# A change to a kernel

A Trainium2 kernel in raw Bass. Each change is traced through the code before it is run; then its result is given, and at the end why.

## The inputs

From the reference program:

~~~python
kernel_name = 'mk_adaln_d1_jaxref_r8_2db6c0'
_drawn_inputs = setup_inputs
def setup_inputs(seed: int=0):
    np.random.seed(seed)
    _w = jnp.asarray
    def _L0_attn_setup():
        import jax, jax.numpy as jnp
        import numpy as np
        BH = 32
        BW = 32
        key = jax.random.key(seed)
        k1, k2, k3, k4 = jax.random.split(key, 4)
        B, S, K, N = (2, 256, 512, 512)
        data = jax.random.normal(k1, (B, S, K), dtype=jnp.float32)
        weight = jax.random.normal(k2, (N, K), dtype=jnp.float32) * 0.02
        bias = jax.random.normal(k3, (N,), dtype=jnp.float32) * 0.02
        Nb, Kb = (N // BH, K // BW)
        block_on = jax.random.uniform(k4, (Nb, Kb)) < 0.3
        mask = jnp.repeat(jnp.repeat(block_on, BH, axis=0), BW, axis=1).astype(jnp.int32)
        return {'data': data, 'mask': mask, 'weight': weight, 'bias': bias}
    _L0_attn_in = _L0_attn_setup()
    def _L0_ffn_setup():
        import jax, jax.numpy as jnp
        import numpy as np
        DIM = 512
        HID = 1376
        R = 16
        SCALING = 32.0 / 16.0
        def _lora_linear(x, w, a, b):
            base = jnp.einsum('bsd,od->bso', x, w)
            low = jnp.einsum('bsr,or->bso', jnp.einsum('bsd,rd->bsr', x, a), b)
            return base + low * SCALING
        key = jax.random.key(seed)
        ks = jax.random.split(key, 10)
        s_in = 1.0 / np.sqrt(DIM)
        s_hid = 1.0 / np.sqrt(HID)
        return {'x': jax.random.normal(ks[0], (4, 256, DIM), jnp.float32), 'w1': jax.random.normal(ks[1], (HID, DIM), jnp.float32) * s_in, 'w3': jax.random.normal(ks[2], (HID, DIM), jnp.float32) * s_in, 'w2': jax.random.normal(ks[3], (DIM, HID), jnp.float32) * s_hid, 'lora_A1': jax.random.normal(ks[4], (R, DIM), jnp.float32) * s_in, 'lora_B1': jax.random.normal(ks[5], (HID, R), jnp.float32) * 0.02, 'lora_A3': jax.random.normal(ks[6], (R, DIM), jnp.float32) * s_in, 'lora_B3': jax.random.normal(ks[7], (HID, R), jnp.float32) * 0.02, 'lora_A2': jax.random.normal(ks[8], (R, HID), jnp.float32) * s_hid, 'lora_B2': jax.random.normal(ks[9], (DIM, R), jnp.float32) * 0.02}
    _L0_ffn_in = _L0_ffn_setup()
    _L0_c = _w((lambda *s: np.random.randn(*s).astype(np.float32) * 0.05)(2, 512))
    _L0_wmod = _w((lambda *s: np.random.randn(*s).astype(np.float32) * 0.05)(512, 6 * 512) * 512 ** (-0.5))
    _d = {'L0_attn_data': _L0_attn_in['data'], 'L0_attn_mask': _L0_attn_in['mask'], 'L0_attn_weight': _L0_attn_in['weight'], 'L0_attn_bias': _L0_attn_in['bias'], 'L0_ffn_w1': _L0_ffn_in['w1'], 'L0_ffn_w3': _L0_ffn_in['w3'], 'L0_ffn_w2': _L0_ffn_in['w2'], 'L0_ffn_lora_A1': _L0_ffn_in['lora_A1'], 'L0_ffn_lora_B1': _L0_ffn_in['lora_B1'], 'L0_ffn_lora_A3': _L0_ffn_in['lora_A3'], 'L0_ffn_lora_B3': _L0_ffn_in['lora_B3'], 'L0_ffn_lora_A2': _L0_ffn_in['lora_A2'], 'L0_ffn_lora_B2': _L0_ffn_in['lora_B2'], 'L0_c': _L0_c, 'L0_wmod': _L0_wmod}
    _x0 = _d['L0_attn_data']
    _d['L0_attn_data'] = jax.random.normal(jax.random.fold_in(jax.random.key(seed), 1), (2, 512, 512), dtype=_x0.dtype)
    del _x0
    return _d
def setup_inputs(seed=0):
    import zlib
    import numpy as np
    out = dict(_drawn_inputs(seed))
    spreads = {}
    factors = {'L0_attn_bias': 8.0}
    for name, (base, spread) in spreads.items():
        noise = np.random.default_rng([zlib.crc32(name.encode()), seed]).standard_normal(out[name].shape)
        drawn = base * np.exp(spread * noise) if base else spread * noise
        out[name] = jnp.asarray(drawn.astype(out[name].dtype))
    for name, factor in factors.items():
        out[name] = (out[name] * factor).astype(out[name].dtype)
    return out
~~~

## The kernel

This version passes the check below. Parts that the changes do not touch are left out, as marked.

~~~python
from contextlib import ExitStack
import numpy as np
import concourse.bass as bass
from concourse import mybir
P = 128
ALU = mybir.AluOpType
ACT = mybir.ActivationFunctionType
AX = mybir.AxisListType
F32 = mybir.dt.float32
F32R = mybir.dt.float32r
I32 = mybir.dt.int32
B, S, D, HID, R = 2, 512, 512, 1376, 16
# ... lines 13 to 16 left out
KT = D // P
T = S // P
TILES = B * T
NORMS = 2 * TILES
HT = -(-HID // P)
WIDTH = [min(P, HID - j * P) for j in range(HT)]
NB = D // BLOCK
# ... lines 24 to 30 stand in the diff
A2_COLS = -(-HT // 2) * P
LORA_B2, LORA_B13 = 0, 2 * D
LORA_A13 = LORA_B13 + HID
LORA_A2 = LORA_A13 + D
LORA_COLS = LORA_A2 + A2_COLS
LORA_EARLY = 3
LORA_CUTS = [(LORA_B13, LORA_B13 + 2 * P), (LORA_A13, LORA_A2 + P), (LORA_B2, LORA_B13),
             (LORA_B13 + 2 * P, LORA_A13), (LORA_A2 + P, LORA_COLS)]
LORA_A = (1, 4)
# ... lines 40 to 55 stand in the diff
        jobs += MERGES[3 * (s + 1):3 * (s + 2)]
        if s in STEP_TURN:
            jobs.append(("turn", STEP_TURN[s]))
# ... lines 59 to 65 stand in the diff
    with ExitStack() as ctx:
        def sb(name, shape, dt=F32, at=ctx):
            return at.enter_context(nc.sbuf_tensor(name, shape, dt))
        def sem(name):
            return ctx.enter_context(nc.semaphore(name))
        xt = sb("xt", [P, B, T, D])
        ht_hi = [sb(f"ht_hi{b}", [P, KT, S], F32R) for b in range(B)]
        ht_lo = [sb(f"ht_lo{b}", [P, KT, S], F32R) for b in range(B)]
        work = sb("work", [P, T, D])
# ... lines 75 to 82 left out
        shift = sb("shift", [P, 2, KT, B])
        one_plus = sb("one_plus", [P, 2, KT, B])
        stats = sb("stats", [P, 2, 6])
# ... lines 86 to 92 stand in the diff
                up_hi.append(sb(f"w13_hi{j}", [P, KT, 2, WIDTH[j]], F32R, at))
                up_lo.append(sb(f"w13_lo{j}", [P, KT, 2, WIDTH[j]], F32R, at))
                down_hi.append(sb(f"w2_hi{j}", [P, D], F32R, at))
# ... lines 96 to 98 left out
        with ExitStack() as early:
            mask_sb = sb("mask_sb", [P, KT, D], I32, at=early)
# ... lines 101 to 107 stand in the diff
            gates_a = sb("gates_a", [P, P], at=early)
            gate_abs = sb("gate_abs", [P, P], at=early)
            wmod_sb = sb("wmod_sb", [P, KT, 6 * D], at=early)
            wa_hi = [sb(f"wa_hi{k}", [P, D], F32R, at=early) for k in range(KT)]
            wa_lo = [sb(f"wa_lo{k}", [P, D], F32R, at=early) for k in range(KT)]
# ... lines 113 to 131 stand in the diff
        wa_loaded = [sem(f"wa_loaded{k}") for k in range(KT)]
        wmod_a_loaded = [sem(f"wmod_a_loaded{h}") for h in range(2)]
        wmod_ga_loaded = sem("wmod_ga_loaded")
        wmod_f_loaded = sem("wmod_f_loaded")
        wmod_gf_loaded = sem("wmod_gf_loaded")
# ... lines 137 to 142 stand in the diff
        bias_ready = sem("bias_ready")
        ones_ready = sem("ones_ready")
        half_on_ready = sem("half_on_ready")
# ... lines 146 to 151 left out
        wa_high_ready = sem("wa_high_ready")
        wa_ready = sem("wa_ready")
# ... lines 154 to 160 left out
        gates_ready = sem("gates_ready")
        spread_out = sem("spread_out")
        gate_row_ready = sem("gate_row_ready")
        gate_row_loaded = [sem(f"gate_row_loaded{b}") for b in range(B)]
        stats_ready = sem("stats_ready")
        moments_ready = sem("moments_ready")
# ... lines 167 to 169 left out
        centre_ready = sem("centre_ready")
        normed = sem("normed")
        normed_by_act = sem("normed_by_act")
        turned = sem("turned")
        h_ready = sem("h_ready")
# ... lines 175 to 197 left out
        def f32(ap):
            return ap.bitcast(F32)
        def weight_parts(r):
            j, n = divmod(r, 3)
            if n < 2:
                half = slice(n * KT // 2, (n + 1) * KT // 2)
# ... lines 204 to 206 left out
        def lora_place(n):
            start = sum(hi - lo for lo, hi in LORA_CUTS[n // LORA_EARLY * LORA_EARLY:n])
            return lora_raw[:, start:start + LORA_CUTS[n][1] - LORA_CUTS[n][0]]
# ... lines 210 to 216 stand in the diff
            return acc[0] if k else side[0]
        def mod_bank(second):
            return up_a if second else up_b
        def merge_bank(r):
            return side[r] if r < FIRST_MERGES else side[SIDE[("merge", r)] % 2]
# ... lines 222 to 224 left out
        def x1_done(n):
            by_pool = sum(m in X1_POOL for m in range(n + 1))
            return (x1_by_pool, by_pool) if n in X1_POOL else (x1_by_dve, n + 1 - by_pool)
# ... lines 228 to 234 left out
        def _(sp):
            def load_x(b):
                for t in range(T):
                    sp.dma_start(xt[:, b, t], x_rows[b, :, t]).then_inc(x_loaded[b][t], 16)
            def load_attention(k):
                sp.dma_start(mask_sb[:, k], mask[:, k]).then_inc(mask_loaded[k], 16)
                sp.dma_start(wa[:, k], weight[:, k]).then_inc(wa_loaded[k], 16)
            def load_lora(n):
                lo, hi = LORA_CUTS[n]
                if n == LORA_EARLY:
                    sp.wait_ge(parts_ready, LORA_EARLY)
                sp.dma_start(lora_place(n), lora[:, lo:hi]).then_inc(lora_loaded[n], 16)
            def load_mod(lo, hi, loaded, ks=slice(0, KT)):
                sp.dma_start(wmod_sb[:, ks, lo * D:hi * D], wmod_rows[:, ks, lo * D:hi * D]).then_inc(loaded, 16)
            load_x(0)
            load_mod(SHIFT_A, GATE_A, wmod_a_loaded[0], slice(0, KT // 2))
            sp.dma_start(mask_sb[:, 0], mask[:, 0]).then_inc(mask_loaded[0], 16)
            load_mod(SHIFT_A, GATE_A, wmod_a_loaded[1], slice(KT // 2, KT))
# ... lines 253 to 260 stand in the diff
            for r in range(3 * HT):
                if r == 2:
                    load_mod(GATE_F, GATE_F + 1, wmod_gf_loaded)
                    load_lora(2)
                elif r == 4:
                    for n in range(LORA_EARLY, len(LORA_CUTS)):
# ... lines 267 to 269 left out
                sp.dma_start(raw[:, r % SLOTS], ffn[r]).then_inc(raw_loaded[r % SLOTS], 16)
            for b in range(B):
                sp.wait_ge(*((down_gated, T) if b else (gates_ready, 2)))
                for q in range(KT):
                    row = q * QUAD + b
                    sp.dma_start(gate_row[:, q * P:(q + 1) * P],
                                 gates_f[row:row + 1].unsqueeze(1).broadcast_to([1, P, P])
                                 ).then_inc(gate_row_loaded[b], 16)
            for n in range(TILES):
                sp.wait_ge(*x2_done(n))
                sp.dma_start(out_rows[n // T, :, n % T], xt[:, n // T, n % T]).then_inc(stored, 16)
# ... lines 281 to 286 stand in the diff
            def root(n, count):
                pool.wait_ge(moments_ready, n + count)
                at = slice(n, n + count)
                nc.gpsimd.tensor_scalar(rstd[:, at], moments[:, at, 1], EPS, None, ALU.add
                                        ).then_inc(variance_ready, count)
                pool.wait_ge(variance_ready, n + count)
                nc.gpsimd.tensor_tensor(rstd[:, at], rstd[:, at], exponent[:, 0:count], ALU.pow
                                        ).then_inc(rstd_ready, count)
            def low(q):
                i, k = divmod(q, KT)
                b, _ = PASSES[i]
                pool.wait_ge(high_ready, q + 1)
                if q < CHUNKS:
                    pool.wait_ge(h_ready, q + 1)
                    src, tile = hbuf[:, q % 2], (slice(None), k)
                else:
                    src = work[:, k].rearrange("p (k s) -> p k s", k=KT)
                    tile = (slice(None), slice(None), slice(k * P, (k + 1) * P))
                nc.gpsimd.tensor_tensor(ht_lo[b][tile], src, f32(ht_hi[b][tile]), ALU.subtract
                                        ).then_inc(low_by_pool, 1)
            def spread(j):
                w = WIDTH[j]
                pool.wait_ge(parts_ready, 1 if j < 2 else len(LORA_CUTS))
                pool.wait_ge(half_on_ready, 1)
                if j:
                    pool.wait_ge(merge_out, 3 * (j - 1) + 2)
                for n in range(2):
                    nc.gpsimd.tensor_scalar(b13[:, n, 0:w],
                                            f32(parts[:, LORA_B13 + j * P:LORA_B13 + j * P + w]),
                                            half_on[:, n:n + 1], None, ALU.mult).then_inc(b13_ready, 1)
            def add_x1(n):
                b, t = divmod(n, T)
                pool.wait_ge(attn_gated, n + 1)
                nc.gpsimd.tensor_tensor(xt[:, b, t], mid[n % T], xt[:, b, t], ALU.add).then_inc(x1_by_pool, 1)
            def add_x2(n):
# ... lines 322 to 351 stand in the diff
                    add_x1(n)
            spread(2)
            spread(3)
            root(3 * T, 2)
            root(3 * T + 2, 2)
            spread(4)
            spread(5)
            low(12)
            spread(6)
            low(13)
            spread(7)
            low(14)
            spread(8)
            low(15)
            spread(9)
            spread(10)
            for n in range(TILES):
                if n in X2_POOL:
# ... lines 370 to 397 stand in the diff
                b, second = PASSES[i]
                return shift[:, second, k, b:b + 1], one_plus[:, second, k, b:b + 1]
            def high(q):
                i, k = divmod(q, KT)
                b, second = PASSES[i]
                act.wait_ge(turned, q + 1)
                if second:
                    act.wait_ge(attn_out, T * (b + 1))
                act.wait_ge(cols_ready, 1 + second)
                bias_col, scale = columns_of(q)
                nc.scalar.activation(ht_hi[b][:, k], turn_bank(q)[:], ACT.Identity, bias=bias_col, scale=scale
                                     ).then_inc(high_ready, 1)
            def whole(q):
# ... lines 411 to 414 left out
                nc.scalar.activation(hbuf[:, q % 2], turn_bank(q)[:], ACT.Identity, bias=bias_col, scale=scale
                                     ).then_inc(h_ready, 1)
            def modulate_tile(t):
                b, second = PASSES[3]
                act.wait_ge(turned, CHUNKS + t + 1)
                act.wait_ge(cols_ready, 2)
                src = side[SIDE[("turn", t)] % 2]
                for k in range(KT):
                    last = nc.scalar.activation(
                        work[:, t, k * P:(k + 1) * P], src[:, k * P:(k + 1) * P], ACT.Identity,
                        bias=shift[:, second, k, b:b + 1], scale=one_plus[:, second, k, b:b + 1])
                last.then_inc(h_ready, 1)
                act.wait_ge(h_ready, CHUNKS + t + 1)
                act.wait_ge(attn_out, TILES)
                nc.scalar.activation(ht_hi[b][:, :, t * P:(t + 1) * P], work[:, t].rearrange("p (k s) -> p k s", k=KT),
                                     ACT.Copy).then_inc(high_ready, 1)
            def weight_high(r):
                act.wait_ge(merged, r + 1)
                src, dst, _ = weight_parts(r)
                nc.scalar.activation(dst, src, ACT.Copy).then_inc(w_high_ready, 1)
            def gate_size(n):
                act.wait_ge(gate_out, n + 1)
                if n:
                    act.wait_ge(gates_ready, 1)
                nc.scalar.activation(gate_abs[:], gate_rows_out(n), ACT.Abs, scale=2.0
                                     ).then_inc(gate_abs_ready, 1)
            def gate_copy(b):
                act.wait_ge(spread_out, b + 1)
                act.wait_ge(block_on_ready, KT)
                nc.scalar.activation(gate_row_a[b], acc[2 + b][:], ACT.Copy).then_inc(gate_row_ready, 1)
            def lora_high(n):
                lo, hi = LORA_CUTS[n]
                act.wait_ge(lora_loaded[n], 16)
                nc.scalar.activation(parts[:, lo:hi], lora_place(n), ACT.Copy).then_inc(parts_high_ready, 1)
            def masked_weight_high(k):
                act.wait_ge(wa_masked, k + 1)
# ... lines 451 to 456 stand in the diff
            whole(0)
            masked_weight_high(1)
# ... lines 459 to 461 left out
            high(2)
            whole(2)
# ... lines 464 to 487 stand in the diff
            high(9)
            whole(8)
# ... lines 490 to 495 left out
            for n in range(LORA_EARLY, len(LORA_CUTS)):
                lora_high(n)
            for s in range(B * HT):
# ... lines 499 to 503 left out
                nc.scalar.activation(g[0:w], up_a[0:w], ACT.Silu).then_inc(silu_ready, 1)
# ... lines 505 to 508 left out
                nc.scalar.activation(g_hi[s % 2][0:w], g[0:w], ACT.Copy).then_inc(g_high_ready, 1)
                if more:
                    weight_high(3 * (s + 1) + 2)
                if s in STEP_TURN:
                    modulate_tile(STEP_TURN[s])
# ... lines 514 to 519 stand in the diff
                if second:
# ... lines 521 to 531 stand in the diff
                dve.wait_ge(rstd_ready, n + 1)
                if i:
                    dve.wait_ge(turned, KT * i)
                nc.vector.tensor_scalar(work[:, t], xt[:, b, t], moments[:, n, 0:1], rstd[:, n:n + 1],
                                        ALU.subtract, ALU.mult).then_inc(normed, 1)
            def centres(n):
                dve.wait_ge(rstd_ready, n + 2)
                at = slice(n, n + 2)
                nc.vector.scalar_tensor_tensor(centre[:, at], moments[:, at, 0], -1.0, rstd[:, at],
                                               ALU.mult, ALU.mult).then_inc(centre_ready, 2)
            def low(q):
                i, k = divmod(q, KT)
                b, _ = PASSES[i]
                dve.wait_ge(high_ready, q + 1)
                dve.wait_ge(h_ready, q + 1)
                nc.vector.tensor_tensor(ht_lo[b][:, k], hbuf[:, q % 2], f32(ht_hi[b][:, k]), ALU.subtract
                                        ).then_inc(low_by_dve, 1)
            def columns(second):
                dve.wait_ge(cols_out, 1 + second)
                src = up_a[:, second * HALF:(second + 1) * HALF].rearrange("p (c v h b) -> p v h c b", c=2, v=2, h=2)
                nc.vector.tensor_copy(shift[:, second].rearrange("p (h c) b -> p h c b", h=2), src[:, 0, :, :, 0:B])
                nc.vector.tensor_scalar(one_plus[:, second].rearrange("p (h c) b -> p h c b", h=2),
                                        src[:, 1, :, :, 0:B], 1.0, None, ALU.add).then_inc(cols_ready, 1)
# ... lines 555 to 559 left out
            def mask_weight(k):
                blocks = slice(k * NB, (k + 1) * NB)
# ... lines 562 to 564 left out
                dve.wait_ge(block_on_ready, k + 1)
                dve.wait_ge(wa_loaded[k], 16)
# ... lines 567 to 575 stand in the diff
                nc.vector.tensor_scalar(dst[:], gate_rows_out(n), 0.0, -0.5, ALU.is_ge, ALU.add
                                        ).then_inc(gate_sign_ready, 1)
                dve.wait_ge(gate_sign_ready, n + 1)
                nc.vector.scalar_tensor_tensor(dst[:], gate_abs[:], 2 * GATE_MIN, dst[:], ALU.max, ALU.mult
                                               ).then_inc(gates_ready, 1)
            def lora_part(n):
                lo, hi = LORA_CUTS[n]
                keep = KEEP_A if n in LORA_A else KEEP_B
                dve.wait_ge(parts_high_ready, n + 1)
                nc.vector.scalar_tensor_tensor(parts[:, lo:hi], f32(parts[:, lo:hi]), const[:, keep:keep + 1],
                                               lora_place(n), ALU.mult, ALU.add).then_inc(parts_ready, 1)
            def attn_gate(n):
                b, t = divmod(n, T)
                dve.wait_ge(attn_out, n + 1)
                dve.wait_ge(gate_row_ready, b + 1)
# ... lines 591 to 593 left out
            def add_x1(n):
                b, t = divmod(n, T)
                dve.wait_ge(attn_gated, n + 1)
                nc.vector.tensor_tensor(xt[:, b, t], mid[n % T], xt[:, b, t], ALU.add).then_inc(x1_by_dve, 1)
# ... lines 598 to 606 left out
            def weight_low(r):
                src, high, low_part = weight_parts(r)
                dve.wait_ge(w_high_ready, r + 1)
                nc.vector.tensor_tensor(low_part, src, f32(high), ALU.subtract).then_inc(w_ready, 1)
            def down_end(n):
# ... lines 612 to 616 left out
                nc.vector.tensor_tensor(work[:, t], acc[t][:], gate_row[:], ALU.mult).then_inc(down_gated, 1)
                if n in X2_POOL:
# ... lines 619 to 673 stand in the diff
            for n in range(T, 2 * T):
                attn_gate(n)
            for s in range(B * HT):
                w = WIDTH[s % HT]
# ... lines 678 to 686 stand in the diff
                    weight_low(3 * (s + 1))
# ... lines 688 to 690 left out
                nc.vector.tensor_tensor(g[0:w], up_b[0:w], g[0:w], ALU.mult).then_inc(g_ready, 1)
                if more:
                    merge(3 * (s + 1) + 2)
# ... lines 694 to 699 stand in the diff
                if s in (1, 2):
                    n = 3 * T + 2 * (s - 1)
                    norm(n)
                    norm(n + 1)
# ... lines 704 to 709 left out
        def _(pe):
            def free_side(job):
                n = SIDE[job]
                if n < 2:
                    pe.wait_ge(h_ready, CHUNKS - 1 + n)
                else:
                    kind, index = SIDE_JOBS[n - 2]
                    if kind == "turn":
                        pe.wait_ge(h_ready, CHUNKS + index + 1)
                    else:
                        pe.wait_ge(merged, index + 1)
# ... lines 721 to 730 stand in the diff
                    pe.wait_ge(gates_ready, 2)
                elif i == 2:
# ... lines 733 to 745 stand in the diff
                    nc.tensor.matmul(side[1][:], ht_lo[1][:, 0, 0:P], ht_lo[1][:, 0], start=True, stop=True)
            def mod_rows_part(second, ks):
                for k in ks:
                    if second:
# ... lines 750 to 753 left out
                    for q in range(4):
                        at = ((SHIFT_A, SCALE_A), (SHIFT_F, SCALE_F))[second][q // 2] * D + q % 2 * HALF
                        last = nc.tensor.matmul(mod_bank(second)[q * QUAD:(q + 1) * QUAD, 0:HALF], silu_c[:, k],
                                                wmod_sb[:, k, at:at + HALF], start=(k == 0), stop=(k == KT - 1))
                if KT - 1 in ks:
                    last.then_inc(mod_out, 1)
            def columns(second):
# ... lines 761 to 767 stand in the diff
                if n:
                    pe.wait_ge(wmod_gf_loaded, 16)
                    pe.wait_ge(attn_gated, 2)
                else:
                    pe.wait_ge(wmod_ga_loaded, 16)
                    pe.wait_ge(block_on_ready, KT)
                for k in range(KT):
                    for q in range(4):
                        at = vector * D + q * P
                        last = nc.tensor.matmul(gate_rows_out(n)[q * QUAD:(q + 1) * QUAD], silu_c[:, k],
                                                wmod_sb[:, k, at:at + P], start=(k == 0), stop=(k == KT - 1))
# ... lines 779 to 785 stand in the diff
                                            gates_a[:], start=True, stop=True)
                last.then_inc(spread_out, 1)
            def mask_blocks(k):
                blocks = slice(k * NB, (k + 1) * NB)
                pe.wait_ge(mask_summed, k + 1)
                if k:
                    pe.wait_ge(block_on_ready, k)
                    pe.wait_ge(h_ready, 1)
                nc.tensor.matmul(mask_bank(k)[:, blocks], const[:, BLOCK_ONES:BLOCK_ONES + P], mask_part[:, blocks],
                                 start=True, stop=True).then_inc(mask_out, 1)
            def attend_bias(b):
                if b:
                    pe.wait_ge(gate_row_ready, B)
                    pe.wait_ge(h_ready, 2 * KT)
                for t in range(T):
                    nc.tensor.matmul(attn_bank(b, t)[:], ones[:], bias_parts[:], start=True, stop=False)
            def attend(b, k, m):
                if m == 0:
                    pe.wait_ge(high_ready, KT * b + k + 1)
                    if b == 0:
                        pe.wait_ge(wa_high_ready, k + 1)
                elif m == 1:
                    if b == 0:
                        pe.wait_ge(wa_ready, k + 1)
                else:
                    pe.wait_ge(*low_done(KT * b + k))
                h, w = ((ht_hi, wa_hi), (ht_hi, wa_lo), (ht_lo, wa_hi))[m]
                for t in range(T):
                    nc.tensor.matmul(attn_bank(b, t)[:], h[b][:, k, t * P:(t + 1) * P], w[k][:], start=False, stop=False)
            def attend_last(b):
                k = KT - 1
                pe.wait_ge(high_ready, KT * (b + 1))
                if b == 0:
                    pe.wait_ge(wa_ready, KT)
# ... lines 820 to 827 left out
            def merge(r):
# ... lines 829 to 834 left out
                dst = merge_bank(r)
                if n < 2:
                    pe.wait_ge(b13_ready, 2 * (j + 1))
                    for k in range(KT // 2):
                        at = LORA_A13 + (n * KT // 2 + k) * P
                        last = nc.tensor.matmul(dst[:, k * 2 * w:(k + 1) * 2 * w], parts[:, at:at + P],
                                                b13[:, :, 0:w], start=True, stop=True)
                else:
                    at, b2 = LORA_A2 + (j // 2) * P, LORA_B2 + j % 2 * D
                    last = nc.tensor.matmul(dst[0:w], parts[:, at:at + w], parts[:, b2:b2 + D], start=True, stop=True)
                last.then_inc(merge_out, 1)
            def up(s, n, dst, signal):
# ... lines 847 to 849 left out
                for m, (w_part, h) in enumerate([(up_hi, ht_hi), (up_lo, ht_hi), (up_hi, ht_lo)]):
                    if m == 1:
                        pe.wait_ge(w_ready, 3 * j + 2)
                    for k in range(KT):
# ... lines 854 to 857 left out
                        last = nc.tensor.matmul(dst[0:w], w_part[j][:, k, n], h[b][:, k],
                                                start=(m == 0 and k == 0), stop=(m == 2 and k == KT - 1))
                last.then_inc(signal, 1)
            def down(s, t):
# ... lines 862 to 868 left out
                nc.tensor.matmul(acc[t][:], hi, down_hi[j][0:w], start=(j == 0), stop=False)
                nc.tensor.matmul(acc[t][:], hi, down_lo[j][0:w], start=False, stop=False)
                last = nc.tensor.matmul(acc[t][:], lo, down_hi[j][0:w], start=False, stop=(j == HT - 1))
                if j == HT - 1:
                    last.then_inc(down_out, 1)
            pe.wait_ge(warm_ready, 1)
            for _ in range(WARM_MATMULS):
# ... lines 876 to 886 stand in the diff
            fill(FILL_COLS)
            columns(0)
            fill(FILL_H)
# ... lines 890 to 894 left out
            attend(0, 0, 0)
            mask_blocks(1)
            attend(0, 0, 1)
            attend(0, 0, 2)
            mask_blocks(2)
            attend(0, 1, 0)
# ... lines 901 to 924 stand in the diff
            merge(1)
            for m in range(3):
                attend(1, 2, m)
# ... lines 928 to 932 left out
            pe.wait_ge(parts_ready, LORA_EARLY)
            merge(2)
            for s in range(B * HT):
# ... lines 936 to 939 left out
                pe.wait_ge(*((silu_ready, s) if s else (h_ready, CHUNKS - 1)))
# ... lines 941 to 944 left out
                pe.wait_ge(*((g_ready, s) if s else (h_ready, CHUNKS)))
                up(s, 1, up_b, h3_out)
                if s == 1:
                    pe.wait_ge(parts_ready, len(LORA_CUTS))
# ... lines 949 to 959 left out
def launch_inputs(x, mask, weight, bias, w1, w3, w2, a1, b1, a3, b3, a2, b2, c, wmod):
    def by_feature(m):
        return m.reshape(KT, P, -1).transpose(1, 0, 2)
    ffn = np.zeros((3 * HT, P, D), np.float32)
# ... lines 964 to 967 left out
    def stack(rows):
        return np.tile(rows, (RANKS // R, 1))
    lora = np.zeros((P, LORA_COLS), np.float32)
    for n, (a, b) in enumerate(((a1, b1), (a3, b3))):
        rows = slice(n * RANKS, (n + 1) * RANKS)
        lora[rows, LORA_B13:LORA_B13 + HID] = stack(b.T)
        lora[rows, LORA_A13:LORA_A13 + D] = stack(a)
        lora[rows, LORA_B2 + n * D:LORA_B2 + (n + 1) * D] = stack(b2.T)
    for j, w in enumerate(WIDTH):
        at = LORA_A2 + (j // 2) * P
        lora[(j % 2) * RANKS:(j % 2 + 1) * RANKS, at:at + w] = stack(a2[:, j * P:j * P + w])
    p = np.arange(P)
    consts = np.zeros((P, CONST_COLS), np.float32)
    consts[:, BLOCK_ONES:BLOCK_ONES + P] = p[:, None] // BLOCK == p // BLOCK
    consts[:, KEEP_B] = -(p // (2 * R) % 2)
# ... lines 983 to 988 stand in the diff
        "weight": by_feature(weight.T),
# ... lines 990 to 998 stand in the diff
           L0_ffn_lora_A1, L0_ffn_lora_B1, L0_ffn_lora_A3, L0_ffn_lora_B3, L0_ffn_lora_A2, L0_ffn_lora_B2,
# ... lines 1000 to 1007 left out
    for name, a in launch_inputs(*(np.asarray(g) for g in given)).items():
# ... lines 1009 to 1012 left out
    build(nc, out=out, **args)
    return run_bass_kernel_spmd(nc, [arrays], core_ids=[0]).results[0]["out"]
~~~

## The check

Each version is built for the chip and then run in the instruction-level simulator with its race detector on. The run must end, and the outputs must be finite and agree with the reference within bounds. A version can fail by a data race, a semaphore race, a deadlock, NaN or inf, wrong values, a read of memory that it has not written, or a refusal by the build. The simulator fills memory that was never written with NaN and refuses most reads of bytes that still belong to an earlier tile. The race detector takes semaphore waits and drains, with what follows from them, as order. Queue order serves between TensorE's matmuls and transposes, except in the row-tile case below; on another engine it does not order a compute instruction's write after an earlier compute instruction's read, whatever the distance. It also counts as data races, when nothing orders them, two engines on one PSUM bank and 32-partition quadrant, reads included; two matmuls from different row tiles of one tiling mode into one bank and quadrant; and two Pool instructions in which different Q7 cores both read or both write the same 16 partitions, the cores being counted from each operand's start partition. A wait on an engine's compute instruction covers its earlier compute instructions. Most reads of SBUF or PSUM bytes last written under another tensor's name are refused, padding included.

## Change 1, to the kernel above

~~~diff
--- before.py
+++ after.py
@@ -24,7 +24,7 @@
 HALF = D // 2
 SLOTS = 4
 EARLY_TILES = 2
-WARM_MATMULS = 10
+WARM_MATMULS = 26
 RANKS = 4 * R
 QUAD = 32
 SHIFT_A, SCALE_A, GATE_A, SHIFT_F, SCALE_F, GATE_F = range(6)
@@ -40,16 +40,18 @@
 LORA_RAW = sum(hi - lo for lo, hi in LORA_CUTS[0:LORA_EARLY])
 BLOCK_ONES, KEEP_B, KEEP_A = 0, P, P + 1
 HALF_ON = P + 2
-CONST_COLS = P + 4
+IDENT = P + 4
+MOD_C = IDENT + P
+CONST_COLS = MOD_C + B * KT
 PASSES = [(0, 0), (1, 0), (0, 1), (1, 1)]
 CHUNKS = 12
 LOW_DVE = (8, 9, 10, 11)
-X1_POOL = (0, 1, 4, 5, 6, 7)
+X1_POOL = (0, 1, 2, 4, 5, 6, 7)
 X2_POOL = (0, 1, 2, T, T + 2)
 STEP_TURN = {3: 0, 4: 1, 5: 2, 6: 3}
 MERGES = [("merge", r) for r in range(3 * HT)]
 FIRST_MERGES = 2
-FILL_MOD, FILL_TURN, FILL_COLS, FILL_H = 0, 0, 0, 0
+FILL_TURN, FILL_COLS, FILL_H = 3, 3, 2
 def side_jobs():
     jobs = [MERGES[2]]
     for s in range(HT):
@@ -59,7 +61,7 @@
     return jobs
 SIDE_JOBS = side_jobs()
 SIDE = {job: n for n, job in enumerate(SIDE_JOBS)}
-def build(nc, x, mask, weight, bias, ffn, lora, c, wmod, identity, consts, out):
+def build(nc, x, mask, weight, bias, ffn, lora, wmod, consts, out):
     x_rows = x.rearrange("(b p t) d -> b p t d", b=B, p=P)
     out_rows = out.rearrange("b (p t) d -> b p t d", p=P)
     wmod_rows = wmod.rearrange("(k p) n -> p k n", p=P)
@@ -86,7 +88,7 @@
         moments = sb("moments", [P, NORMS, 2])
         rstd = sb("rstd", [P, NORMS])
         exponent = sb("exponent", [P, T])
-        centre = sb("centre", [P, 2 * T])
+        centre = sb("centre", [P, 3 * T])
         half_on = sb("half_on", [P, 2])
         def weight_tiles(js, at):
             for j in js:
@@ -101,7 +103,6 @@
             wa = sb("wa", [P, KT, D], at=early)
             mask_part = sb("mask_part", [P, KT * NB], at=early)
             block_on = sb("block_on", [P, KT * NB], at=early)
-            ct = sb("ct", [P, KT, QUAD], at=early)
             silu_c = sb("silu_c", [P, KT, QUAD], at=early)
             bias_raw = sb("bias_raw", [QUAD + 1, D], at=early)
             mod_rows = sb("mod_rows", [P, 2, HALF], at=early)
@@ -113,19 +114,17 @@
             bias_parts = sb("bias_parts", [P, D], F32R, at=early)
             ones = sb("ones", [P, P], F32R, at=early)
             hbuf = sb("hbuf", [P, 2, S], at=early)
+            lora_raw = sb("lora_raw", [P, LORA_RAW], at=early)
             const = sb("const", [P, CONST_COLS], at=early)
-            lora_raw = sb("lora_raw", [P, LORA_RAW], at=early)
-            ident = sb("ident", [P, P], at=early)
         weight_tiles(range(EARLY_TILES, HT), ctx)
+        ident = const[:, IDENT:IDENT + P]
         mid = [wa[:, t] for t in range(T)]
         gate_row_a = [mask_sb[:, b].bitcast(F32) for b in range(B)]
         acc = [ctx.enter_context(nc.psum_tensor(f"acc{t}", [P, D], F32)) for t in range(T)]
         up_a = ctx.enter_context(nc.psum_tensor("up_a", [P, S], F32))
         up_b = ctx.enter_context(nc.psum_tensor("up_b", [P, S], F32))
         side = [ctx.enter_context(nc.psum_tensor(f"side{n}", [P, 512], F32)) for n in range(2)]
-        c_loaded = sem("c_loaded")
         const_loaded = sem("const_loaded")
-        ident_loaded = sem("ident_loaded")
         bias_loaded = sem("bias_loaded")
         x_loaded = [[sem(f"x_loaded{b}_{t}") for t in range(T)] for b in range(B)]
         mask_loaded = [sem(f"mask_loaded{k}") for k in range(KT)]
@@ -137,6 +136,7 @@
         lora_loaded = [sem(f"lora_loaded{n}") for n in range(len(LORA_CUTS))]
         raw_loaded = [sem(f"raw_loaded{n}") for n in range(SLOTS)]
         warm_ready = sem("warm_ready")
+        silu_c_cleared = sem("silu_c_cleared")
         silu_c_ready = sem("silu_c_ready")
         bias_cleared = sem("bias_cleared")
         bias_high_ready = sem("bias_high_ready")
@@ -210,7 +210,7 @@
         front = [up_a, up_b, *side]
         def turn_bank(q):
             i, k = divmod(q, KT)
-            return (acc[k], (acc[1], acc[2], acc[3], acc[1])[k], (up_b, up_a, *side)[k])[i]
+            return (acc[k], (acc[1], acc[0], acc[2], acc[3])[k], (up_b, up_a, *side)[k])[i]
         def attn_bank(b, t):
             return acc[t] if b else front[t]
         def mask_bank(k):
@@ -253,8 +253,8 @@
             sp.dma_start(wa[:, 0], weight[:, 0]).then_inc(wa_loaded[0], 16)
             for k in range(1, KT):
                 load_attention(k)
+            load_mod(GATE_A, SHIFT_F, wmod_ga_loaded)
             load_x(1)
-            load_mod(GATE_A, SHIFT_F, wmod_ga_loaded)
             load_lora(0)
             load_lora(1)
             load_mod(SHIFT_F, GATE_F, wmod_f_loaded)
@@ -281,6 +281,7 @@
             sp.wait_ge(stored, 16 * TILES)
         @block.gpsimd
         def _(pool):
+            nc.gpsimd.memset(silu_c[:], 0.0).then_inc(silu_c_cleared, 1)
             nc.gpsimd.memset(exponent[:], -0.5).then_inc(exponent_ready, 1)
             nc.gpsimd.memset(f32(bias_parts[:]), 0.0).then_inc(bias_cleared, 1)
             nc.gpsimd.memset(f32(ones[:]), 1.0).then_inc(ones_ready, 1)
@@ -322,30 +323,38 @@
                 b, t = divmod(n, T)
                 pool.wait_ge(down_gated, n + 1)
                 nc.gpsimd.tensor_tensor(xt[:, b, t], work[:, t], xt[:, b, t], ALU.add).then_inc(x2_by_pool, 1)
+            def masked_weight_low(k):
+                pool.wait_ge(wa_high_ready, k + 1)
+                nc.gpsimd.tensor_tensor(wa_lo[k][:], wa[:, k], f32(wa_hi[k][:]), ALU.subtract).then_inc(wa_ready, 1)
             pool.wait_ge(ones_ready, 1)
             pool.wait_ge(exponent_ready, 1)
             root(0, 2)
+            root(2, 2)
             pool.wait_ge(rstd_ready, 2)
             pool.wait_ge(bias_high_ready, 2)
             nc.gpsimd.tensor_tensor(bias_parts[QUAD:QUAD + 1], bias_raw[QUAD:QUAD + 1],
                                     f32(bias_parts[QUAD:QUAD + 1]), ALU.subtract).then_inc(bias_ready, 1)
             pool.wait_ge(bias_ready, 1)
-            root(2, 2)
+            masked_weight_low(0)
             low(0)
+            masked_weight_low(1)
             low(1)
+            masked_weight_low(2)
             low(2)
-            low(3)
             root(T, 2)
             root(T + 2, 2)
+            masked_weight_low(3)
+            low(3)
             low(KT)
             low(KT + 1)
             low(KT + 2)
             low(KT + 3)
-            spread(0)
             add_x1(0)
             add_x1(1)
+            add_x1(2)
             root(2 * T, 2)
             root(2 * T + 2, 2)
+            spread(0)
             spread(1)
             for n in range(T, TILES):
                 if n in X1_POOL:
@@ -370,28 +379,29 @@
                     add_x2(n)
         @block.scalar
         def _(act):
-            act.dma_start(ident[:], identity).then_inc(ident_loaded, 16)
-            act.dma_start(ct[:], c).then_inc(c_loaded, 16)
             act.dma_start(const[:], consts).then_inc(const_loaded, 16)
             for row in range(2):
                 act.dma_start(bias_raw[row * QUAD:row * QUAD + 1], bias[row:row + 1]).then_inc(bias_loaded, 16)
-            act.wait_ge(c_loaded, 16)
-            nc.scalar.activation(silu_c[:], ct[:], ACT.Silu).then_inc(silu_c_ready, 1)
-            act.wait_ge(bias_loaded, 32)
-            act.wait_ge(bias_cleared, 1)
-            for row in range(2):
-                at = slice(row * QUAD, row * QUAD + 1)
-                nc.scalar.activation(bias_parts[at], bias_raw[at], ACT.Copy).then_inc(bias_high_ready, 1)
+            act.wait_ge(const_loaded, 16)
+            act.wait_ge(silu_c_cleared, 1)
+            nc.scalar.activation(silu_c[:, :, 0:B], const[:, MOD_C:MOD_C + B * KT].rearrange("p (k b) -> p k b", b=B),
+                                 ACT.Silu).then_inc(silu_c_ready, 1)
+            def bias_high():
+                act.wait_ge(bias_loaded, 32)
+                act.wait_ge(bias_cleared, 1)
+                for row in range(2):
+                    at = slice(row * QUAD, row * QUAD + 1)
+                    nc.scalar.activation(bias_parts[at], bias_raw[at], ACT.Copy).then_inc(bias_high_ready, 1)
             def mod_evacuate(second):
                 act.wait_ge(mod_out, 1 + second)
                 nc.scalar.activation(mod_rows[:, second], mod_bank(second)[:, 0:HALF], ACT.Copy
                                      ).then_inc(mod_rows_ready, 1)
             def norm(n):
                 i, t = divmod(n, T)
-                act.wait_ge(centre_ready, n - T * i - 1 + 2 * i)
+                act.wait_ge(centre_ready, 2 * i + 2)
                 if i:
-                    act.wait_ge(turned, KT)
-                nc.scalar.activation(work[:, t], xt[:, i, t], ACT.Identity, bias=centre[:, n:n + 1],
+                    act.wait_ge(turned, KT * i)
+                nc.scalar.activation(work[:, t], xt[:, PASSES[i][0], t], ACT.Identity, bias=centre[:, n:n + 1],
                                      scale=rstd[:, n:n + 1]).then_inc(normed_by_act, 1)
             def columns_of(q):
                 i, k = divmod(q, KT)
@@ -451,6 +461,7 @@
                 nc.scalar.activation(wa_hi[k][:], wa[:, k], ACT.Copy).then_inc(wa_high_ready, 1)
             norm(2)
             norm(3)
+            bias_high()
             mod_evacuate(0)
             masked_weight_high(0)
             high(0)
@@ -464,24 +475,26 @@
             masked_weight_high(3)
             high(3)
             whole(3)
+            gate_size(0)
             norm(T + 2)
             norm(T + 3)
+            gate_copy(0)
+            gate_copy(1)
             high(4)
             whole(4)
-            gate_size(0)
             high(5)
             whole(5)
             high(6)
             whole(6)
-            gate_copy(0)
             high(7)
             whole(7)
-            gate_copy(1)
             lora_high(0)
             lora_high(1)
             lora_high(2)
             mod_evacuate(1)
             gate_size(1)
+            norm(2 * T)
+            norm(2 * T + 1)
             weight_high(0)
             weight_high(1)
             high(8)
@@ -514,6 +527,8 @@
         @block.vector
         def _(dve):
             nc.vector.memset(f32(ht_lo[1][:, 0]), 1.0).then_inc(warm_ready, 1)
+            def moment_place(n):
+                return {2 * T + 2: 2 * T + 3, 2 * T + 3: 2 * T + 2}.get(n, n)
             def moment(n):
                 i, t = divmod(n, T)
                 b, second = PASSES[i]
@@ -521,11 +536,12 @@
                     dve.wait_ge(*x1_done(T * b + t))
                 else:
                     dve.wait_ge(x_loaded[b][t], 16)
-                if n >= 2:
-                    dve.wait_ge(moments_ready, n - 1)
-                nc.vector.bn_stats(stats[:, n % 2], xt[:, b, t]).then_inc(stats_ready, 1)
-                dve.wait_ge(stats_ready, n + 1)
-                nc.vector.bn_aggr(moments[:, n], stats[:, n % 2]).then_inc(moments_ready, 1)
+                at = moment_place(n)
+                if at >= 2:
+                    dve.wait_ge(moments_ready, at - 1)
+                nc.vector.bn_stats(stats[:, at % 2], xt[:, b, t]).then_inc(stats_ready, 1)
+                dve.wait_ge(stats_ready, at + 1)
+                nc.vector.bn_aggr(moments[:, n], stats[:, at % 2]).then_inc(moments_ready, 1)
             def norm(n):
                 i, t = divmod(n, T)
                 b, _ = PASSES[i]
@@ -567,9 +583,6 @@
                 tile = wa[:, k].rearrange("p (n c) -> p n c", c=BLOCK)
                 nc.vector.tensor_tensor(tile, tile, block_on[:, blocks].unsqueeze(2).broadcast_to([P, NB, BLOCK]),
                                         ALU.mult).then_inc(wa_masked, 1)
-            def masked_weight_low(k):
-                dve.wait_ge(wa_high_ready, k + 1)
-                nc.vector.tensor_tensor(wa_lo[k][:], wa[:, k], f32(wa_hi[k][:]), ALU.subtract).then_inc(wa_ready, 1)
             def gates_of(n):
                 dst = (gates_a, gates_f)[n]
                 dve.wait_ge(gate_abs_ready, n + 1)
@@ -619,55 +632,51 @@
                     return
                 dve.wait_ge(down_gated, n + 1)
                 nc.vector.tensor_tensor(xt[:, b, t], work[:, t], xt[:, b, t], ALU.add).then_inc(x2_by_dve, 1)
-            dve.wait_ge(const_loaded, 16)
-            nc.vector.tensor_copy(half_on[:], const[:, HALF_ON:HALF_ON + 2]).then_inc(half_on_ready, 1)
             moment(0)
             moment(1)
             moment(2)
             moment(3)
+            dve.wait_ge(const_loaded, 16)
+            nc.vector.tensor_copy(half_on[:], const[:, HALF_ON:HALF_ON + 2]).then_inc(half_on_ready, 1)
             norm(0)
             norm(1)
             centres(2)
             mask_sum(0)
             mask_weight(0)
             columns(0)
-            masked_weight_low(0)
             mask_sum(1)
             mask_weight(1)
             mask_sum(2)
-            masked_weight_low(1)
             mask_weight(2)
             mask_sum(3)
-            masked_weight_low(2)
             mask_weight(3)
+            gates_of(0)
             moment(4)
             moment(5)
-            masked_weight_low(3)
             moment(6)
             moment(7)
             norm(T)
             norm(T + 1)
             centres(T + 2)
-            gates_of(0)
             lora_part(0)
             lora_part(1)
             for n in range(T):
                 attn_gate(n)
-            add_x1(2)
             add_x1(3)
             moment(2 * T)
             moment(2 * T + 1)
+            moment(2 * T + 3)
+            moment(2 * T + 2)
+            centres(2 * T)
+            norm(2 * T + 2)
+            norm(2 * T + 3)
             columns(1)
-            moment(2 * T + 2)
-            moment(2 * T + 3)
             gates_of(1)
-            lora_part(2)
-            for n in range(2 * T, 3 * T):
-                norm(n)
             merge(0)
             merge(1)
             weight_low(0)
             weight_low(1)
+            lora_part(2)
             for q in range(2 * KT, 3 * KT):
                 low(q)
             merge(2)
@@ -678,9 +687,6 @@
                 more = s + 1 < HT
                 if s + 1 <= HT:
                     weight_low(3 * (s + 1) - 1)
-                if s == 0:
-                    for n in range(LORA_EARLY, len(LORA_CUTS)):
-                        lora_part(n)
                 if more:
                     merge(3 * (s + 1))
                     merge(3 * (s + 1) + 1)
@@ -694,6 +700,9 @@
                 dve.wait_ge(g_high_ready, s + 1)
                 nc.vector.tensor_tensor(g_lo[s % 2][0:w], g[0:w], f32(g_hi[s % 2][0:w]),
                                         ALU.subtract).then_inc(g_low_ready, 1)
+                if s == 0:
+                    for n in range(LORA_EARLY, len(LORA_CUTS)):
+                        lora_part(n)
                 if s == 1:
                     for n in range(3 * T, 4 * T):
                         moment(n)
@@ -721,10 +730,14 @@
                 return side[n % 2]
             def turn(q):
                 i, k = divmod(q, KT)
-                pe.wait_ge(normed_by_act, min(2 + 2 * i, 4))
-                pe.wait_ge(normed, (2, 4, 8)[i])
+                pe.wait_ge(normed_by_act, 2 + 2 * i)
+                pe.wait_ge(normed, 2 + 2 * i)
                 if i == 1:
-                    pe.wait_ge(h_ready, (2, 3, 4, 5)[k])
+                    pe.wait_ge(h_ready, (2, 1, 3, 4)[k])
+                    if k == 1:
+                        pe.wait_ge(gates_ready, 1)
+                    elif k > 1:
+                        pe.wait_ge(gate_row_ready, k - 1)
                 elif i == 2 and k < 2:
                     pe.wait_ge(attn_gated, T)
                     pe.wait_ge(cols_ready, 2)
@@ -733,13 +746,13 @@
                     pe.wait_ge(merged, k - 1)
                 dst = turn_bank(q)
                 for t in range(T):
-                    last = nc.tensor.transpose(dst[:, t * P:(t + 1) * P], work[:, t, k * P:(k + 1) * P], ident[:])
+                    last = nc.tensor.transpose(dst[:, t * P:(t + 1) * P], work[:, t, k * P:(k + 1) * P], ident)
                 last.then_inc(turned, 1)
             def turn_tile(t):
                 dst = free_side(("turn", t))
-                pe.wait_ge(normed, 2 + T + t + 1)
+                pe.wait_ge(normed, 6 + t + 1)
                 for k in range(KT):
-                    last = nc.tensor.transpose(dst[:, k * P:(k + 1) * P], work[:, t, k * P:(k + 1) * P], ident[:])
+                    last = nc.tensor.transpose(dst[:, k * P:(k + 1) * P], work[:, t, k * P:(k + 1) * P], ident)
                 last.then_inc(turned, 1)
             def fill(count):
                 for _ in range(count):
@@ -761,7 +774,7 @@
                 pe.wait_ge(mod_rows_ready, 1 + second)
                 for c in range(2):
                     at = second * HALF + c * P
-                    last = nc.tensor.transpose(up_a[:, at:at + P], mod_rows[:, second, c * P:(c + 1) * P], ident[:])
+                    last = nc.tensor.transpose(up_a[:, at:at + P], mod_rows[:, second, c * P:(c + 1) * P], ident)
                 last.then_inc(cols_out, 1)
             def gate_rows(n):
                 vector = GATE_F if n else GATE_A
@@ -779,7 +792,7 @@
                 last.then_inc(gate_out, 1)
             def gate_spread(b):
                 pe.wait_ge(gates_ready, 1)
-                pe.wait_ge(h_ready, 6 + b)
+                pe.wait_ge(h_ready, 3 + b)
                 for q in range(KT):
                     row = q * QUAD + b
                     last = nc.tensor.matmul(acc[2 + b][:, q * P:(q + 1) * P], ident[:, row:row + 1].broadcast_to([P, P]),
@@ -876,11 +889,8 @@
                 nc.tensor.matmul(acc[0][:], ht_lo[1][:, 0, 0:P], ht_lo[1][:, 0], start=True, stop=True)
             pe.wait_ge(silu_c_ready, 1)
             mod_rows_part(0, (0, 1))
-            pe.wait_ge(ident_loaded, 16)
-            fill(FILL_MOD)
             for q in range(KT):
                 turn(q)
-            pe.wait_ge(const_loaded, 16)
             mask_blocks(0)
             fill(FILL_TURN)
             mod_rows_part(0, (2, 3))
@@ -901,24 +911,26 @@
             attend(0, 1, 1)
             mask_blocks(3)
             attend(0, 1, 2)
-            for m in range(3):
-                attend(0, 2, m)
+            attend(0, 2, 0)
+            gate_rows(0)
+            attend(0, 2, 1)
+            attend(0, 2, 2)
+            attend(0, 3, 0)
+            gate_spread(0)
+            gate_spread(1)
             turn(4)
             turn(5)
-            gate_rows(0)
-            attend(0, 3, 0)
             turn(6)
-            gate_spread(0)
             turn(7)
-            gate_spread(1)
             attend_last(0)
             attend_bias(1)
             for m in range(3):
                 attend(1, 0, m)
             mod_rows_part(1, range(KT))
-            for m in range(3):
-                attend(1, 1, m)
+            attend(1, 1, 0)
             columns(1)
+            attend(1, 1, 1)
+            attend(1, 1, 2)
             gate_rows(1)
             pe.wait_ge(parts_ready, 2)
             merge(0)
@@ -983,6 +995,8 @@
     consts[:, KEEP_A] = -(p // R % 2)
     for n in range(2):
         consts[:, HALF_ON + n] = p // RANKS == n
+    consts[:, IDENT:IDENT + P] = np.eye(P)
+    consts[:, MOD_C:] = by_feature(c.T).reshape(P, KT * B)
     return {
         "x": x.reshape(B * S, D),
         "mask": by_feature(mask.T),
@@ -990,9 +1004,7 @@
         "bias": np.tile(bias, (2, 1)),
         "ffn": ffn,
         "lora": lora,
-        "c": np.pad(by_feature(c.T), ((0, 0), (0, 0), (0, QUAD - B))),
         "wmod": wmod,
-        "identity": np.eye(P, dtype=np.float32),
         "consts": consts,
     }
 def kernel(L0_attn_data, L0_attn_mask, L0_attn_weight, L0_attn_bias, L0_ffn_w1, L0_ffn_w3, L0_ffn_w2,
~~~

### Trace

1. Hunks in order.
   - Constants: `WARM_MATMULS` 26. `const` gains the identity (cols 132..259) and c (260..267). `X1_POOL` gains 2. `FILL_TURN, FILL_COLS, FILL_H` go from 0 to 3, 3, 2.
   - Buffers: `ct` and `ident` go, `centre` is `[P, 3 * T]`, `lora_raw` stands before `const`. `silu_c_cleared` is added, `c_loaded` and `ident_loaded` go.
   - `turn_bank`: pass 1 uses acc1, acc0, acc2, acc3.
   - SP: `wmod_ga_loaded` comes before `load_x(1)`.
   - Pool: memset of `silu_c`, `root(2, 2)` earlier, `masked_weight_low` taken from DVE, `add_x1(2)`, later `spread(0)`.
   - ACT: Silu from `const`, later `bias_high`, `gate_size`/`gate_copy` earlier, `norm(8)`, `norm(9)`.
   - DVE: moments 11 and 10 swapped, `gates_of(0)` earlier, `lora_part` calls later.
   - PE: new waits in `turn`, real fills, `gate_rows(0)`, the spreads and `columns(1)` earlier. The host packs `consts`.

2. Operands. `by_feature(c.T)` is [P, KT, B]; reshaped to 8 columns it matches `"p (k b) -> p k b"`. 128+4+128+8 = 268 columns. Silu writes `silu_c[:, :, 0:B]`; the other 30 columns come from the Pool memset, ordered by `act.wait_ge(silu_c_cleared, 1)`. PE waits `silu_c_ready`, which follows ACT's `const_loaded` wait, so the identity in `turn(0)` and the block ones in `mask_blocks(0)` are ordered although PE's own two waits went. Closed.

3. Aliasing after `early` closes. Does a late weight tile overwrite `const` too soon? With 16 blocks, early offsets are: wmod_sb 22528..71680, wa_hi ..79872, wa_lo ..88064, bias_parts ..90112, ones ..90624, hbuf ..94720, lora_raw (1920 cols) ..102400, const ..103472. Late tiles take 12288 bytes each from j=2, so j=10 starts at 98304 and `w13_lo10` spans 101376..104448. It is written by `weight_low(30)`, in step s=9. The last identity read is turn tile 3, around s=6, and the last KEEP read is at s=0. `lora_raw` lies under j=9 and 10, also late. The late tiles reach 108544 and set the peak, so the early sum does not raise it.

4. Pool cores. The bias subtraction starts at partition 32, so its core 0 touches core 2's partitions. `root(2, 2)` now precedes it, with only `pool.wait_ge(rstd_ready, 2)`. Is its `pow` unordered? `bias_high()` stands after ACT's `norm(2)`, which waits `centre_ready` 2. `centres(2)` waits `rstd_ready` 4, that `pow`'s increment. Thus `bias_high_ready` 2 implies it has finished. The `silu_c` memset is covered by ACT's earlier wait, and the others by `bias_cleared`, `ones_ready`, `exponent_ready`. After it, `pool.wait_ge(bias_ready, 1)` stands. The check asks for order between such instructions; the chain supplies it.

5. Fills. `fill` writes side[1] from `ht_lo[1][:, 0]`, memset before `warm_ready`. At that time turns use acc, `mask_blocks(0)` side[0], mod rows up_b and columns up_a, so side[1] has no other engine. The later writer of `ht_lo[1][:, 0]` is Pool `low(4)`, after `high_ready` 5, after turned 5, after all fills. The lines between `fill(FILL_H)` and `attend(0, 0, 0)` are left out, but in PE queue order they come after the fills.

6. Weight low parts. Pool waits `wa_high_ready` k+1, itself behind `wa_masked`. PE waits `wa_ready`. `mid[t]` is the same memory as `wa[:, t]`: `attn_gate` waits `attn_out`, whose `attend_last` waits `wa_ready` 4, so Pool has read it.

7. Moments. `moment(11)` has place 10: waits moments_ready 9, uses stats slot 0, waits stats_ready 11. `moment(10)` has place 11: waits 10, slot 1, then 12. `x1_done(3)` gives x1_by_dve 1 and `x1_done(2)` gives x1_by_pool 3. `moment(12)` waits 11, the aggregation that read slot 0. `root(10, 2)` waits 12, covering both. `centres` runs for 2, 6, 8, giving centre_ready 2, 4, 6; ACT waits 2i+2, so 2, 4, 6. `centre[:, 8:10]` fits 12 columns.

8. Norm counts. DVE normalises two tiles in each of three passes, ACT the other two. `turn` waits 2, 4, 6 on each. `turn_tile` waits 7..10, met by `norm(12..15)`. Overwriting `work` needs turned 4, 8, 12 for the passes. ACT's `norm(8)` reads `xt[:, 0, 0]` after centre_ready 6, behind `add_x1(0)` through DVE and Pool.

9. PSUM acc. `gate_spread(0)` writes acc[2] after h_ready 3 (`whole(2)`), `gate_spread(1)` acc[3] after 4. `turn(4)` into acc[1] waits h_ready 2. `turn(5)` into acc[0]: its mask readers are behind `block_on_ready` KT in `gate_rows(0)`, `whole(0)` behind h_ready 1. `gate_rows_out` is left out; whichever bank it names for n=0, PE has waited `gates_ready` 1, and DVE reached that after `gate_abs_ready`, so both readers are done before any pass 1 turn. Could `gate_rows(0)` itself collide? Its line is unseen. The old code kept turns 4 to 7 off acc[0], and the new `gates_ready` wait stands on exactly the acc[0] turn. That points to acc[0], where the block and h_ready waits cover every reader. `turn(6)` and `turn(7)` wait gate_row_ready 1 and 2, the copies of acc[2] and acc[3]. `attend_bias(1)` waits h_ready 8.

10. Deadlock, first part. DVE `gates_of(0)` now blocks moments 4..7. It needs ACT `gate_size(0)`, which needs PE `gate_rows(0)` after `attend(0, 2, 0)`. That needs low(1), wa_high_ready 3, high_ready 3 and block_on_ready 4. Pool delivers low(0), low(1) before `root(4, 2)`, and DVE finishes `mask_weight(3)` before the gate. Then Pool runs the roots, `masked_weight_low(3)` and `low(3)`. Before `turn(4)` PE needs of Pool only wa_ready 3 and low(2), both before the roots. `attend_last(0)` needs wa_ready 4, after roots that do not need it. ACT's `gate_copy` needs the spreads, which precede `turn(4)`. No cycle.

11. Deadlock, second part. DVE `columns(1)` sits after `norm(11)`; that needs Pool `root(10, 2)`, after `add_x1(2)` with attn_gated 3, already issued by DVE. ACT `norm(8)` waits `centres(8)`, earlier on DVE than `gates_of(1)`. `merge(0)` needs `spread(0)`, right after that root and requiring parts_ready 1. SP stops at r=4 for parts_ready 3; `lora_part(2)` comes before the DVE merge of r=2, and needs only the load at r=2. Lora parts 3, 4 move to the end of s=0; the merges 3, 4, 5 there use cut 0 columns, cut 1's A13 columns and first A2 tile, and cut 2. PE asks for 5 at s=1 and Pool in `spread(2)`.

12. `mid[2]` reuse: the guard lines in `attn_gate` are left out, yet DVE `moment(10)` has waited x1_by_pool 3 before `attn_gate(6)`, so Pool's read is over. Values: `norm(8)` and `norm(9)` move to ACT in its scale and bias form, the same up to rounding; the rest moved is unchanged arithmetic on another engine.

13. Nothing followed leads to a failure. The riskiest new access is the Pool bias row beside `root(2, 2)`, closed by `act.wait_ge(centre_ready, 2 * i + 2)` ahead of `bias_high()`. The main remaining doubt is the unseen bank of `gate_rows_out(0)`. The forecast is that the version passes.

Verdict before the run: it passes the check (chance of passing: 84 in 100).

### Result

The version passed the check. It also gave the right result on a Trainium2 chip.

## Why change 1 passed

A near version was refused by the build:

~~~text
AssertionError: ran out of SBUF while allocating tensor w2_lo10 (dt.float32r[128, 512]); need 2048B, have 1472B (base=227872, top=229344)
  line 1025, in kernel: build(nc, out=out, **args)
  line 119, in build: weight_tiles(range(EARLY_TILES, HT), ctx)
  line 99, in weight_tiles: down_lo.append(sb(f"w2_lo{j}", [P, D], F32R, at))
  line 70, in sb: return at.enter_context(nc.sbuf_tensor(name, shape, dt))
~~~

From that version to this one:

~~~diff
--- before.py
+++ after.py
@@ -89,7 +89,6 @@
         rstd = sb("rstd", [P, NORMS])
         exponent = sb("exponent", [P, T])
-        centre = sb("centre", [P, 2 * T])
+        centre = sb("centre", [P, 3 * T])
         half_on = sb("half_on", [P, 2])
-        const = sb("const", [P, CONST_COLS])
         def weight_tiles(js, at):
             for j in js:
@@ -117,4 +116,5 @@
             hbuf = sb("hbuf", [P, 2, S], at=early)
             lora_raw = sb("lora_raw", [P, LORA_RAW], at=early)
+            const = sb("const", [P, CONST_COLS], at=early)
         weight_tiles(range(EARLY_TILES, HT), ctx)
         ident = const[:, IDENT:IDENT + P]
@@ -402,5 +402,5 @@
                 if i:
                     act.wait_ge(turned, KT * i)
-                nc.scalar.activation(work[:, t], xt[:, i, t], ACT.Identity, bias=centre[:, n:n + 1],
+                nc.scalar.activation(work[:, t], xt[:, PASSES[i][0], t], ACT.Identity, bias=centre[:, n:n + 1],
                                      scale=rstd[:, n:n + 1]).then_inc(normed_by_act, 1)
             def columns_of(q):
~~~

The change grows `const` to 268 columns, 1072 bytes per partition. The tight place is SBUF: `weight_tiles(range(EARLY_TILES, HT), ctx)` runs up to the top, and the line that keeps room is `const = sb("const", [P, CONST_COLS], at=early)`.

The near version held `const` in `ctx`, below those tiles. Its message names `w2_lo10`, the last tile: 2048 bytes needed, 1472 free, so 576 short. Moving `const` into `early` gives back 1072 bytes, and `centre` at `[P, 3 * T]` takes 16 more. By this count 480 bytes stay free. The rule, that all live tensors must end by 229344, comes from the message.

The move is safe because of lifetime. `early` ends at 103472 relative to its start, the late tiles at 108544, so `const` adds nothing to the peak. It lies at 102400 to 103472, under `w13_lo10`, first written by `weight_low(30)`. That waits `w_high_ready` 31. ACT reaches `weight_high(30)` only after `modulate_tile(3)`, which waits `turned` 16, after the last `ident` read.

The trace in hindsight. The forecast was right. Step 3 decided it: it placed `const` under `w13_lo10` and showed that the late tiles, not `early`, set the peak. One slip there: "Late tiles take 12288 bytes each from j=2". The tile j=10 is 96 wide and takes 10240; the start 98304 and end 108544 are right all the same. Step 3 left out the 16 bytes that `centre` adds, and gave the last identity read as "around s=6" without naming the ordering wait. Steps 5, 9 and 12 leaned on left-out lines. Step 9 inferred the bank of `gate_rows_out(0)`; the pass settles that doubt for the simulator's detector, and the chip run gave the right result. Step 4's chain through `centre_ready` holds as written.

To carry over. When a constant tensor grows or moves between a short-lived scope and the lasting one, count which scope sets the SBUF peak, then find the wait that puts its last reader before the first write of the tile that reuses its bytes.
